# A change to a kernel

A Trainium2 kernel in Tile for eight cores. Each change is traced through the code before it is run; then its result is given, and at the end why.

## The inputs

From the reference program:

~~~python
kernel_name = 'mk_prb_d1_jaxref_r4_1e84d6'
_drawn_inputs = setup_float32
def setup_float32(seed: int=0):
    np.random.seed(seed)
    _w = jnp.asarray
    def _L0_attn_setup():
        import jax, jax.numpy as jnp
        import numpy as np
        N_HEADS = 16
        HEAD_DIM = 64
        ROPE_THETA = 10000.0
        EPS = 1e-06
        def _rmsnorm(x, w):
            rms = jnp.sqrt(jnp.mean(jnp.square(x), axis=-1, keepdims=True) + EPS)
            return x / rms * w
        def _rope(x, cos, sin):
            x1, x2 = jnp.split(x, 2, axis=-1)
            return jnp.concatenate([x1 * cos - x2 * sin, x1 * sin + x2 * cos], axis=-1)
        key = jax.random.key(0)
        ks = jax.random.split(key, 3)
        B, T, C = (2, 512, 256)
        x = jax.random.normal(ks[0], (B, T, C), dtype=jnp.float32)
        wqkv = jax.random.normal(ks[1], (3 * N_HEADS * HEAD_DIM, C), dtype=jnp.float32) * C ** (-0.5)
        wo = jax.random.normal(ks[2], (C, N_HEADS * HEAD_DIM), dtype=jnp.float32) * (N_HEADS * HEAD_DIM) ** (-0.5)
        q_norm_w = jnp.ones((HEAD_DIM,), dtype=jnp.float32)
        k_norm_w = jnp.ones((HEAD_DIM,), dtype=jnp.float32)
        return {'x': x, 'wqkv': wqkv, 'wo': wo, 'q_norm_w': q_norm_w, 'k_norm_w': k_norm_w}
    _L0_attn_in = _L0_attn_setup()
    def _L0_ffn_setup():
        import jax, jax.numpy as jnp
        import numpy as np
        B, S, H, E = (2, 2048, 256, 8)
        SCALE = 0.5
        key = jax.random.key(0)
        k1, k2 = jax.random.split(key)
        x = jax.random.normal(k1, (B, S, H), dtype=jnp.float32)
        gate_w = jax.random.normal(k2, (E, H), dtype=jnp.float32) * 0.02
        coeff = SCALE * (1.0 + 0.05 * jnp.arange(E, dtype=jnp.float32))
        expert_w = coeff[:, None, None] * jnp.eye(H, dtype=jnp.float32)
        return {'x': x, 'gate_w': gate_w, 'expert_w': expert_w}
    _L0_ffn_in = _L0_ffn_setup()
    _d = {'L0_attn_x': _L0_attn_in['x'], 'L0_attn_wqkv': _L0_attn_in['wqkv'], 'L0_attn_wo': _L0_attn_in['wo'], 'L0_attn_q_norm_w': _L0_attn_in['q_norm_w'], 'L0_attn_k_norm_w': _L0_attn_in['k_norm_w'], 'L0_ffn_gate_w': _L0_ffn_in['gate_w'], 'L0_ffn_expert_w': _L0_ffn_in['expert_w']}
    _x0 = _d['L0_attn_x']
    _d['L0_attn_x'] = jax.random.normal(jax.random.fold_in(jax.random.key(0), 1), (16, 512, 256), dtype=_x0.dtype)
    del _x0
    return _d
def setup_float32(seed=0):
    import zlib
    import numpy as np
    out = dict(_drawn_inputs(seed))
    spreads = {'L0_attn_q_norm_w': (1.0, 0.6), 'L0_attn_k_norm_w': (1.0, 0.6)}
    factors = {}
    for name, (base, spread) in spreads.items():
        noise = np.random.default_rng([zlib.crc32(name.encode()), seed]).standard_normal(out[name].shape)
        drawn = base * np.exp(spread * noise) if base else spread * noise
        out[name] = jnp.asarray(drawn.astype(out[name].dtype))
    for name, factor in factors.items():
        out[name] = (out[name] * factor).astype(out[name].dtype)
    return out
def setup_inputs():
    return {k: jnp.asarray(v).astype(jnp.bfloat16) for k, v in setup_float32(0).items()}
~~~

## The kernel

This version passes the check below.

~~~python
import numpy as np
import ml_dtypes
import concourse.bass as bass
import concourse.tile as tile
from concourse import mybir
from concourse.libnrt import (
    PhysicalAddress,
    get_dma_mask_from_physical,
    logical_to_physical_core_id,
)
from concourse.kernels.custom_comms.operand import DstId, remote_transfer
BF = mybir.dt.bfloat16
F32 = mybir.dt.float32
AF = mybir.ActivationFunctionType
OP = mybir.AluOpType
AX = mybir.AxisListType
PL = mybir.EngineType.Pool
SP = mybir.EngineType.SP
ALLC = ("core_a", "core_b", "hbm")
def input_shard_spec():
    return {"L0_attn_x": (ALLC, None, None)}
def _consts():
    inv_freq = (1.0 / (10000.0 ** (np.arange(0, 64, 2, dtype=np.float32) / 64))).astype(np.float32)
    ang = np.arange(512, dtype=np.float32)[None, :] * inv_freq[:, None]
    cos = np.tile(np.cos(ang), (4, 1))
    sin = np.concatenate([-np.sin(ang), np.sin(ang)] * 2, axis=0)
    ident = np.eye(128)
    blk = np.kron(np.eye(2), np.ones((64, 64)))
    sel = np.zeros((128, 8, 16))
    for j in range(8):
        for h in range(2):
            sel[h * 64:(h + 1) * 64, j, j * 2 + h] = 1.0
    nat = np.zeros((128, 128))
    swp = np.zeros((128, 128))
    for d in range(128):
        nat[d % 64, d] = 1.0
        swp[(d % 64) ^ 32, d] = 1.0
    prm = np.zeros((128, 128))
    for d in range(128):
        prm[d ^ 32, d] = 1.0
    parts = dict(ident=ident, blk=blk, prm=prm, sel=sel.reshape(128, 128), nat=nat, swp=swp, cos=cos, sin=sin)
    off, cols = {}, 0
    for k, v in parts.items():
        off[k] = (cols, cols + v.shape[1])
        cols += v.shape[1]
    return np.concatenate(list(parts.values()), axis=1).astype(np.float32).astype(ml_dtypes.bfloat16), off, cols
def kernel(tc, ins, outs):
    nc = tc.nc
    out = outs[0]
    x = ins["L0_attn_x"]
    wqkv = ins["L0_attn_wqkv"]
    wo = ins["L0_attn_wo"]
    qnw = ins["L0_attn_q_norm_w"]
    knw = ins["L0_attn_k_norm_w"]
    gw = ins["L0_ffn_gate_w"]
    ew = ins["L0_ffn_expert_w"]
    c_np, coff, ccols = _consts()
    cbf = nc.inline_tensor(c_np, name="cbf")
    bs_np = np.zeros((16, 4, 128), np.float32)
    for j in range(4):
        for h in range(2):
            bs_np[j * 2 + h, j, h * 64:(h + 1) * 64] = 1.0
    cbs = nc.inline_tensor(bs_np.reshape(16, 512).astype(ml_dtypes.bfloat16), name="cbs")
    c2_np = np.concatenate([np.triu(np.ones((128, 128)), 1), np.ones((128, 128))], axis=1).astype(np.float32)
    c2d = nc.inline_tensor(c2_np.astype(ml_dtypes.bfloat16), name="c2d")
    io_np = np.concatenate([
        np.tile(np.arange(8), 8), np.tile(np.arange(8) * 128, 8), np.repeat(np.arange(15), 8),
    ]).astype(np.float32)
    iod = nc.inline_tensor(np.ascontiguousarray(np.tile(io_np[None, :], (128, 1))), name="iod")
    V_, A_, G_ = nc.vector, nc.scalar, nc.gpsimd
    with (
        tc.sbuf_pool(name="cst", bufs=1) as cst,
        tc.sbuf_pool(name="wrk", bufs=2) as wrk,
        tc.psum_pool(name="psc", bufs=2) as psc,
        tc.psum_pool(name="pmm", bufs=2) as pmm,
        tc.psum_pool(name="pav", bufs=2) as pav,
    ):
        xs = cst.tile([128, 8, 256], BF, name="xs")
        xv = x[:, :, :].rearrange("b (i p) c -> p (b i) c", p=128)
        cb = cst.tile([128, ccols], BF, name="cb")
        C = {k: cb[:, a:b_] for k, (a, b_) in coff.items()}
        idn = C["ident"]
        wT = cst.tile([128, 2, 3072], BF, name="wT")
        woT = cst.tile([128, 8, 256], BF, name="woT")
        wcol = cst.tile([64, 2], BF, name="wcol")
        nc.sync.dma_start(out=xs[:, 0:4, :], in_=xv[:, 0:4, :])
        nc.scalar.dma_start(out=cb[:], in_=cbf[:, :])
        bsel = cst.tile([16, 4, 128], BF, name="bsel")
        nc.gpsimd.dma_start(out=bsel[:], in_=cbs[:, :].rearrange("p (j d) -> p j d", j=4))
        nc.gpsimd.dma_start(out=wcol[:, 0:1], in_=qnw[:].rearrange("(p o) -> p o", o=1))
        nc.gpsimd.dma_start(out=wcol[:, 1:2], in_=knw[:].rearrange("(p o) -> p o", o=1))
        nc.scalar.dma_start(out=xs[:, 4:8, :], in_=xv[:, 4:8, :])
        nc.scalar.preload_act_table_set("natural_log_exp_and_others")
        for a, b_ in ((0, 256), (256, 1024)):
            for w in range(3):
                nc.sync.dma_start_transpose(out=wT[:, :, w * 1024 + a:w * 1024 + b_], in_=wqkv[w * 1024 + a:w * 1024 + b_, :])
        nc.sync.dma_start_transpose(out=woT[:], in_=wo[:, :])
        ewT = cst.tile([128, 2, 2048], BF, name="ewT")
        nc.sync.dma_start_transpose(out=ewT[:], in_=ew[:, :, :].rearrange("e f c -> (e f) c"))
        c2 = cst.tile([128, 256], BF, name="c2")
        iot = cst.tile([128, 248], F32, name="iot")
        gwn = cst.tile([8, 256], BF, name="gwn")
        nc.gpsimd.dma_start(out=c2[:], in_=c2d[:, :])
        nc.gpsimd.dma_start(out=iot[:], in_=iod[:, :])
        nc.gpsimd.dma_start(out=gwn[:], in_=gw[:, :])
        wrm = cst.tile([128, 512], BF, name="wrm")
        V_.memset(wrm[:], 0.0)
        xg = nc.dram_tensor("xg", [1920, 256], BF, kind="Internal")
        yg = nc.dram_tensor("yg", [1920, 256], BF, kind="Internal")
        nc.gpsimd.dma_start(out=xg[:, :].rearrange("(a p) c -> p a c", p=128),
                            in_=wrm[:, 0:256].rearrange("p (o c) -> p o c", o=1).broadcast_to([128, 15, 256]))
        def warm(n):
            for _ in range(n):
                ps = pav.tile([128, 512], F32, name="wps", tag="av")
                nc.tensor.matmul(ps[:], wrm[:, 0:128], wrm[:], start=True, stop=True)
        xn = cst.tile([128, 8, 256], BF, name="xn")
        xr = cst.tile([128, 8, 256], F32, name="xr")
        mv = cst.tile([128, 8, 2], F32, name="mv")
        rstd = cst.tile([128, 8], F32, name="rstd")
        r1 = cst.tile([128, 8], F32, name="r1")
        nmr = cst.tile([128, 8], F32, name="nmr")
        eps5 = cst.tile([128, 1], F32, name="eps5")
        eps6 = cst.tile([128, 1], F32, name="eps6")
        V_.memset(eps5[:], 1e-5)
        V_.memset(eps6[:], 1e-6)
        xnT = [cst.tile([128, 2, 512], BF, name=f"xnT{b}") for b in range(2)]
        def ln_bn(i):
            st = wrk.tile([128, 6], F32, name="st", bufs=4)
            V_.bn_stats(st[:], xs[:, i, :])
            V_.bn_aggr(mv[:, i, :], st[:])
        def ln_rstd(b):
            s = slice(4 * b, 4 * b + 4)
            A_.activation(rstd[:, s], mv[:, s, 1], AF.Ln, bias=eps5[:])
            A_.activation(rstd[:, s], rstd[:, s], AF.Exp, scale=-0.5)
        def ln_xn(i):
            V_.tensor_scalar(xn[:, i, :], xs[:, i, :], mv[:, i, 0:1], rstd[:, i:i + 1], OP.subtract, OP.mult)
        def ln_t(b):
            pt = pmm.tile([128, 2, 4, 128], BF, name="pt", tag="mm")
            for i in range(4):
                for k in range(2):
                    nc.tensor.transpose(pt[:, k, i, :], xn[:, 4 * b + i, k * 128:(k + 1) * 128], idn)
            pv = pt[:].rearrange("p k i t -> p k (i t)")
            A_.copy(xnT[b][:, 0, :], pv[:, 0, :])
            V_.tensor_copy(xnT[b][:, 1, :], pv[:, 1, :])
        def xresid(b):
            s = slice(4 * b, 4 * b + 4)
            V_.tensor_scalar(r1[:, s], rstd[:, s], 1.0, None, OP.add)
            V_.tensor_tensor(nmr[:, s], mv[:, s, 0], rstd[:, s], OP.mult)
            for i in range(4 * b, 4 * b + 4):
                V_.tensor_scalar(xr[:, i, :], xs[:, i, :], r1[:, i:i + 1], nmr[:, i:i + 1], OP.mult, OP.subtract)
        tC = cst.tile([128, 2, 512], BF, name="tC")
        tS = cst.tile([128, 2, 512], BF, name="tS")
        wcf = cst.tile([128, 4], F32, name="wcf")
        def ropetab():
            ps = pmm.tile([128, 4], F32, name="ps", tag="mm")
            nc.tensor.matmul(ps[:, 0:2], C["nat"][0:64, :], wcol[:], start=True, stop=True)
            nc.tensor.matmul(ps[:, 2:4], C["swp"][0:64, :], wcol[:], start=True, stop=True)
            V_.tensor_copy(wcf[:], ps[:])
        def ropetab2():
            for w in range(2):
                V_.tensor_scalar(tC[:, w, :], C["cos"], wcf[:, w:w + 1], None, OP.mult)
                V_.tensor_scalar(tS[:, w, :], C["sin"], wcf[:, 2 + w:3 + w], None, OP.mult)
        Vt = [cst.tile([128, 4, 16, 65], BF, name=f"V{b}") for b in range(2)]
        for b in range(2):
            G_.memset(Vt[b][:, :, :, 64:65], 1.0)
        oT = [cst.tile([128, 8, 4, 128], BF, name=f"oT{b}") for b in range(2)]
        y = [cst.tile([128, 4, 256], BF, name=f"y{b}") for b in range(2)]
        BATCH = [[0], [1], [2], [3, 4], [5, 6], [7, 8], [9, 10], [11, 12], [13, 14], [15]]
        PEB = (0, 1, 2, 3, 4)
        WHERE = {u: (i, m) for i, us in enumerate(BATCH) for m, u in enumerate(us)}
        rd = nc.dram_tensor("rd", [10, 16, 512], BF, kind="Internal")
        T = {}
        def proj_qk(u, w, eng=None, sq=False):
            b, hp = u // 8, u % 8
            if w == 0:
                T["qk", u] = wrk.tile([128, 2, 512], BF, name="qk", bufs=8)
                T["qs", u] = wrk.tile([128, 2, 512], BF, name="qs", bufs=8)
            qk = T["qk", u]
            o = w * 1024 + hp * 128
            ps = pmm.tile([128, 512], F32, name="ps", tag="mm")
            for k in range(2):
                nc.tensor.matmul(ps[:], wT[:, k, o:o + 128], xnT[b][:, k, :], start=(k == 0), stop=(k == 1))
            if eng is V_:
                V_.tensor_copy(qk[:, w, :], ps[:])
            else:
                A_.copy(qk[:, w, :], ps[:])
            if sq:
                if w == 0:
                    T["sq", u] = wrk.tile([128, 2, 512], BF, name="sq", bufs=6)
                A_.activation(T["sq", u][:, w, :], ps[:], AF.Square)
        def swap(u):
            qk, qs = T["qk", u], T["qs", u]
            for h in range(2):
                for f in range(2):
                    d0, s0 = h * 64 + f * 32, h * 64 + (1 - f) * 32
                    nc.sync.dma_start(out=qs[d0:d0 + 32], in_=qk[s0:s0 + 32])
        def square(u, eng=None, w=None):
            qk = T["qk", u]
            if ("sq", u) not in T:
                T["sq", u] = wrk.tile([128, 2, 512], BF, name="sq", bufs=6)
            sl = slice(0, 2) if w is None else slice(w, w + 1)
            (eng or G_).tensor_tensor(T["sq", u][:, sl], qk[:, sl], qk[:, sl], OP.mult)
        def perm(u):
            for w in range(2):
                T["pq", u, w] = pav.tile([128, 512], F32, name="pq", tag="av")
                nc.tensor.matmul(T["pq", u, w][:], C["prm"], T["qk", u][:, w, :], start=True, stop=True)
        def rope3_pe(u):
            qk, qs = T["qk", u], T["qs", u]
            for w in range(2):
                V_.tensor_tensor(qs[:, w, :], T["pq", u, w][:], tS[:, w, :], OP.mult)
            V_.tensor_tensor(qk[:], qk[:], tC[:], OP.mult)
            V_.tensor_tensor(qk[:], qk[:], qs[:], OP.add)
        def proj_v(u, eng=None):
            b, hp = u // 8, u % 8
            o = 2048 + hp * 128
            ps = pmm.tile([128, 4, 128], F32, name="ps", tag="mm")
            for si in range(4):
                for k in range(2):
                    nc.tensor.matmul(ps[:, si, :], xnT[b][:, k, si * 128:(si + 1) * 128], wT[:, k, o:o + 128], start=(k == 0), stop=(k == 1))
            dst = Vt[b][:, :, 2 * hp:2 * hp + 2, 0:64]
            src = ps[:].rearrange("p i (h d) -> p i h d", h=2)
            if eng is V_:
                V_.tensor_copy(dst, src)
            else:
                A_.copy(dst, src)
        def stats(bt):
            us = BATCH[bt]
            n = len(us)
            sel = C["sel"].rearrange("p (j m) -> p j m", j=8)
            ps = pmm.tile([16, 512], F32, name="ps", tag="mm")
            for m, u in enumerate(us):
                for w in range(2):
                    nc.tensor.matmul(ps[:], sel[:, m * 2 + w, :], T["sq", u][:, w, :], start=(m == 0 and w == 0), stop=(m == n - 1 and w == 1))
            rc_ = wrk.tile([16, 512], BF, name="rcmp", bufs=3)
            A_.activation(ps[:], ps[:], AF.Ln, bias=eps6[0:16], scale=1.0 / 64)
            A_.activation(rc_[:], ps[:], AF.Exp, scale=-0.5)
            if bt in PEB:
                T["rc", bt] = rc_
                return
            rr = wrk.tile([128, 2, 2, 512], BF, name="rr", bufs=3)
            T["rr", bt] = rr
            nc.sync.dma_start(out=rd[bt, 0:4 * n], in_=rc_[0:4 * n, :])
        def stats_load(bt):
            n = len(BATCH[bt])
            rr = T["rr", bt]
            rdv = rd[bt].rearrange("(j h o) t -> h o j t", h=2, o=1)
            for h in range(2):
                nc.sync.dma_start(out=rr[h * 64:(h + 1) * 64, 0:n].rearrange("q m w t -> q (m w) t"),
                                  in_=rdv[h][:, 0:2 * n].broadcast_to([64, 2 * n, 512]))
        ROPE_POOL = ()
        def rope3(u):
            qk, qs = T["qk", u], T["qs", u]
            (G_ if u in ROPE_POOL else V_).tensor_tensor(qk[:], qk[:], tC[:], OP.mult)
            V_.tensor_tensor(qs[:], qs[:], tS[:], OP.mult)
            V_.tensor_tensor(qk[:], qk[:], qs[:], OP.add)
        def rotmul(u):
            T["rot", u] = wrk.tile([128, 2, 512], BF, name="rot", bufs=3)
            bt, m = WHERE[u]
            if bt in PEB:
                for w in range(2):
                    ps = pav.tile([128, 512], F32, name="bps", tag="av")
                    nc.tensor.matmul(ps[:], bsel[:, m * 2 + w, :], T["rc", bt][:], start=True, stop=True)
                    V_.tensor_tensor(T["rot", u][:, w, :], T["qk", u][:, w, :], ps[:], OP.mult)
                return
            V_.tensor_tensor(T["rot", u][:], T["qk", u][:], T["rr", bt][:, m], OP.mult)
        SOFF = {0: 0, 1: 512, 3: 896, 2: 1024}
        RND = ((0,), (1, 3), (2,))
        def scores(u, r):
            rot = T["rot", u]
            S = psc.tile([128, 2, 512], F32, name="S")
            T["S", u, r] = S
            base = SOFF[RND[r][0]]
            for si in RND[r]:
                w = 512 - 128 * si
                o = SOFF[si] - base
                for h in range(2):
                    h_ = slice(64 * h, 64 * h + 64)
                    nc.tensor.matmul(S[:, h, o:o + w], rot[h_, 1, si * 128:(si + 1) * 128], rot[h_, 0, si * 128:512], start=True, stop=True)
        def expo(u, r):
            if r == 0:
                T["P", u] = wrk.tile([128, 2, 1280], BF, name="P", bufs=3)
            pt = T["P", u]
            S = T.pop(("S", u, r))
            base = SOFF[RND[r][0]]
            tot = sum(512 - 128 * si for si in RND[r])
            A_.activation(pt[:, :, base:base + tot], S[:, :, 0:tot], AF.Exp, scale=0.125)
            if r == 1:
                d = pt[:, :, 512:1280].rearrange("p h (k c) -> p h k c", k=2)[:, :, :, 0:128]
                G_.affine_select(d, d, [[0, 2], [0, 2], [1, 128]], OP.is_ge, 0.0, base=0, channel_multiplier=-1)
            else:
                d = pt[:, :, base:base + 128]
                G_.affine_select(d, d, [[0, 2], [1, 128]], OP.is_ge, 0.0, base=0, channel_multiplier=-1)
        def av(u, tp):
            b, hp = u // 8, u % 8
            pt = T["P", u]
            ps = pav.tile([128, 2, 2, 65], F32, name="av")
            for t2 in range(2):
                ti = tp * 2 + t2
                for h in range(2):
                    for si in range(ti + 1):
                        c = SOFF[si] + (ti - si) * 128
                        nc.tensor.matmul(ps[:, t2, h, :], pt[:, h, c:c + 128], Vt[b][:, si, hp * 2 + h, :], start=(si == 0), stop=(si == ti))
            rc = wrk.tile([128, 2, 2, 1], F32, name="rc", bufs=4)
            V_.reciprocal(rc[:], ps[:, :, :, 64:65])
            if tp == 0:
                T["ot", u] = wrk.tile([128, 4, 128], BF, name="ot", bufs=4)
            V_.tensor_tensor(T["ot", u][:, 2 * tp:2 * tp + 2, :].rearrange("p i (h d) -> p i h d", h=2),
                             ps[:, :, :, 0:64], rc[:].broadcast_to([128, 2, 2, 64]), OP.mult)
        def oproj_t(u, eng=None, pool=None):
            b, hp = u // 8, u % 8
            pt = (pool or pmm).tile([128, 4, 128], BF, name="pt", tag="av" if pool is pav else "mm")
            for ti in range(4):
                nc.tensor.transpose(pt[:, ti, :], T["ot", u][:, ti, :], idn)
            if eng is V_:
                V_.tensor_copy(oT[b][:, hp], pt[:])
            else:
                A_.copy(oT[b][:, hp], pt[:])
        def oproj_m(b, ti):
            ps = pmm.tile([128, 256], F32, name="ps", tag="mm")
            for e in range(8):
                nc.tensor.matmul(ps[:], oT[b][:, e, ti, :], woT[:, e, :], start=(e == 0), stop=(e == 7))
            V_.tensor_tensor(y[b][:, ti, :], ps[:], xr[:, b * 4 + ti, :], OP.add)
        def oproj_part(b, ti, acc, e0, e1):
            for e in range(e0, e1):
                nc.tensor.matmul(acc, oT[b][:, e, ti, :], woT[:, e, :], start=(e == 0), stop=(e == 7))
        gwT = cst.tile([128, 2, 8], BF, name="gwT")
        oh = cst.tile([128, 8, 8], BF, name="oh")
        posi = cst.tile([128, 8], mybir.dt.uint32, name="posi")
        eidi = cst.tile([1, 16], mybir.dt.int32, name="eidi")
        V_.memset(eidi[:], 0)
        cum = [cst.tile([128, 16], F32, name=f"cum{i}") for i in range(4)]
        for t_ in cum:
            V_.memset(t_[:, 0:8], 0.0)
        xgT = cst.tile([128, 2, 1920], BF, name="xgT")
        yb = cst.tile([128, 15, 256], BF, name="yb")
        mo = cst.tile([128, 8, 256], BF, name="mo")
        def b8(ap, n, axis):
            if axis == 2:
                return ap.rearrange("p (i o) -> p i o", o=1).broadcast_to([ap.shape[0], ap.shape[1], n])
            return ap.rearrange("p (o e) -> p o e", o=1).broadcast_to([ap.shape[0], n, ap.shape[1]])
        def gate_w():
            pt = pmm.tile([128, 2, 8], BF, name="pt", tag="mm")
            for k in range(2):
                nc.tensor.transpose(pt[:, k, :], gwn[:, k * 128:(k + 1) * 128], idn[0:8, 0:8])
            V_.tensor_copy(gwT[:], pt[:])
        def gate_s():
            ps = pmm.tile([128, 8, 8], F32, name="ps", tag="mm")
            for i in range(8):
                for k in range(2):
                    nc.tensor.matmul(ps[:, i, :], xnT[i // 4][:, k, (i % 4) * 128:(i % 4 + 1) * 128], gwT[:, k, :], start=(k == 0), stop=(k == 1))
            mx = wrk.tile([128, 8], F32, name="mx", bufs=1)
            V_.tensor_reduce(mx[:], ps[:], AX.X, OP.max)
            lt = wrk.tile([128, 8, 8], F32, name="lt", bufs=1)
            V_.tensor_tensor(lt[:], ps[:], b8(mx[:], 8, 2), OP.is_lt)
            io3 = iot[:, 0:64].rearrange("p (i e) -> p i e", i=8)
            V_.scalar_tensor_tensor(lt[:], lt[:], 100.0, io3, OP.mult, OP.add)
            V_.tensor_reduce(mx[:], lt[:], AX.X, OP.min)
            V_.tensor_tensor(oh[:], io3, b8(mx[:], 8, 2), OP.is_equal)
        def gate_p():
            ps = pmm.tile([128, 9, 8], F32, name="ps", tag="mm")
            ohf = oh[:].rearrange("p i e -> p (i e)")
            nc.tensor.matmul(ps[:, 0:8, :], c2[:, 0:128], ohf, start=True, stop=False)
            for d in range(1, 8):
                nc.tensor.matmul(ps[:, d:8, :], c2[:, 128:256], ohf[:, 0:64 - 8 * d], start=False, stop=(d == 7))
            for i in range(8):
                nc.tensor.matmul(ps[:, 8, :], c2[:, 128:256], ohf[:, 8 * i:8 * i + 8], start=(i == 0), stop=(i == 7))
            t1 = wrk.tile([128, 8, 8], F32, name="t1", bufs=1)
            V_.tensor_tensor(t1[:], ps[:, 8, :].rearrange("p (e o) -> p e o", o=1).broadcast_to([128, 8, 8]),
                             iot[:, 64:128].rearrange("p (e j) -> p e j", e=8), OP.is_gt)
            V_.tensor_reduce(cum[0][:, 8:16], t1[:], AX.X, OP.add)
            for d in range(3):
                o = 1 << d
                V_.tensor_tensor(cum[d + 1][:, 8:16], cum[d][:, 8:16], cum[d][:, 8 - o:16 - o], OP.add)
            base = wrk.tile([128, 8], F32, name="base", bufs=1)
            V_.tensor_tensor(base[:], cum[3][:, 8:16], cum[0][:, 8:16], OP.subtract)
            V_.tensor_scalar(base[:], base[:], 128.0, None, OP.mult)
            V_.tensor_tensor(t1[:], ps[:, 0:8, :], b8(base[:], 8, 1), OP.add)
            V_.tensor_tensor(t1[:], t1[:], oh[:], OP.mult)
            pf = wrk.tile([128, 8], F32, name="pf", bufs=1)
            V_.tensor_reduce(pf[:], t1[:], AX.X, OP.add)
            V_.tensor_copy(posi[:], pf[:])
            t2 = wrk.tile([1, 15, 8], F32, name="t2", bufs=1)
            V_.tensor_tensor(t2[:], b8(cum[3][0:1, 8:16], 15, 1), iot[0:1, 128:248].rearrange("p (j e) -> p j e", j=15), OP.is_le)
            ef = wrk.tile([1, 15], F32, name="ef", bufs=1)
            V_.tensor_reduce(ef[:], t2[:], AX.X, OP.add)
            V_.tensor_scalar(eidi[:, 0:15], ef[:], 7.0, 256.0, OP.min, OP.mult)
        SC = []
        def scatter(i):
            d = G_.indirect_dma_start(out=xg[:, :], out_offset=bass.IndirectOffsetOnAxis(ap=posi[:, i:i + 1], axis=0), in_=xn[:, i, :], in_offset=None)
            for p in SC:
                tc.declare_no_dep(d.ins, p.ins, reason="token rows go to distinct slots")
            SC.append(d)
        def xg_load():
            d = nc.sync.dma_start_transpose(out=xgT[:], in_=xg[:, :])
            for p in SC:
                tc.add_manual_dep(d.ins, p.ins.name, mybir.DependencyInfo(mybir.DependencyClass.Sync, mybir.DependencyReason.DATA), reason="slots filled")
        EID = []
        def moe_ids():
            _, vals = nc.values_load_multi_w_load_instructions(
                eidi[0:1, 0:16], engines=[mybir.EngineType.PE], min_val=0, max_val=1792,
                skip_runtime_bounds_check_because="the expert index was clamped to 7 before it was scaled by 256")
            EID.extend(vals)
        def moe_mm(j0, eng=None):
            n = min(2, 15 - j0)
            ps = pmm.tile([128, 2, 256], F32, name="ps", tag="mm")
            for q in range(n):
                j = j0 + q
                r = EID[j]
                for k in range(2):
                    nc.tensor.matmul(ps[:, q, :], xgT[:, k, j * 128:(j + 1) * 128], ewT[:, k, bass.ds(r, 256)], start=(k == 0), stop=(k == 1))
            if eng is V_:
                V_.tensor_copy(yb[:, j0:j0 + n, :], ps[:, 0:n, :])
            else:
                A_.copy(yb[:, j0:j0 + n, :], ps[:, 0:n, :])
        def yg_store():
            nc.sync.dma_start(out=yg[:, :].rearrange("(j p) c -> p j c", p=128), in_=yb[:])
        def gather(i):
            G_.indirect_dma_start(out=mo[:, i, :], out_offset=None, in_=yg[:, :], in_offset=bass.IndirectOffsetOnAxis(ap=posi[:, i:i + 1], axis=0))
        def moe_add(b):
            V_.tensor_tensor(xr[:, 4 * b:4 * b + 4, :], xr[:, 4 * b:4 * b + 4, :], mo[:, 4 * b:4 * b + 4, :], OP.add)
        ENGS = {mybir.EngineType.PE, mybir.EngineType.Activation, mybir.EngineType.DVE, PL, SP}
        recv = nc.dram_tensor("recv", [2, 7, 512, 256], BF, kind="Internal")
        ov2 = out[:, :, :].rearrange("(r b) t c -> b r t c", b=2)
        same = all(
            logical_to_physical_core_id(lg, 0, trn_type="TRN2") == logical_to_physical_core_id(lg, 1, trn_type="TRN2")
            for lg in range(128)
        )
        n_arm = 128 if same else 512
        pieces = [(0, 0, 4), (1, 0, 2), (1, 2, 2)]
        PROJ = {2: [5, 6], 3: [7, 8]}
        PROJ.update({u: [u + 5] for u in range(4, 11)})
        PROJV = {2: [2, 3], 3: [4, 5]}
        PROJV.update({u: [u + 2] for u in range(4, 14)})
        STAT = {3: 4, 4: 5, 6: 6, 8: 7, 10: 8, 11: 9}
        FILL = {u: [] for u in range(2, 16)}
        FILL[2] += [gate_w]
        FILL[3] += [gate_s]
        FILL[4] += [gate_p]
        for i in range(8):
            FILL[5 + i // 4] += [lambda i=i: scatter(i)]
        FILL[6] += [lambda: xresid(0), xg_load]
        FILL[7] += [lambda: xresid(1)]
        for q in range(8):
            FILL[8 + q // 3] += [lambda q=q: moe_mm(2 * q, None if q % 2 else V_)]
        FILL[10] += [yg_store]
        FILL[7] += [moe_ids]
        for i in range(8):
            FILL[11 + i // 4] += [lambda i=i: gather(i)]
        FILL[12] += [lambda: moe_add(0), lambda: oproj_m(0, 0), lambda: oproj_m(0, 1)]
        FILL[13] += [lambda: moe_add(1), lambda: oproj_m(0, 2), lambda: oproj_m(0, 3)]
        def step(u):
            pj = PROJ.get(u, [])
            scores(u, 1)
            expo(u, 0)
            if u == 2:
                stats(3)
            if u in STAT:
                stats(STAT[u])
            if u < 15:
                rotmul(u + 1)
            for v in pj:
                proj_qk(v, 0)
            av(u - 1, 0)
            if u + 2 < 16:
                rope3(u + 2)
            expo(u, 1)
            scores(u, 2)
            for v in pj:
                proj_qk(v, 1)
                swap(v)
                square(v)
            if u in STAT and STAT[u] not in PEB:
                stats_load(STAT[u])
            if u == 2:
                for i in range(4, 8):
                    ln_xn(i)
            av(u - 1, 1)
            if u < 15:
                scores(u + 1, 0)
            expo(u, 2)
            for v in PROJV.get(u, []):
                proj_v(v, V_)
            if u == 2:
                ln_t(1)
            oproj_t(u - 2)
            for f in FILL.get(u, []):
                f()
        with tc.manual_schedule(engines=ENGS):
            warm(12)
            for i in range(4):
                ln_bn(i)
            ln_rstd(0)
            ropetab()
            warm(2)
            for i in range(4):
                ln_xn(i)
            ln_t(0)
            proj_qk(0, 0)
            ropetab2()
            proj_qk(0, 1, V_)
            perm(0)
            square(0, V_, 0)
            square(0, V_, 1)
            proj_qk(1, 0)
            proj_qk(1, 1)
            swap(1)
            stats(0)
            rope3_pe(0)
            square(1, V_)
            proj_qk(2, 0, None, True)
            rotmul(0)
            stats(1)
            ln_bn(4)
            proj_qk(2, 1, None, True)
            swap(2)
            scores(0, 0)
            scores(0, 1)
            expo(0, 0)
            proj_v(0, V_)
            rope3(1)
            expo(0, 1)
            stats(2)
            scores(0, 2)
            rotmul(1)
            proj_qk(3, 0, None, True)
            expo(0, 2)
            scores(1, 0)
            scores(1, 1)
            expo(1, 0)
            proj_qk(3, 1, None, True)
            swap(3)
            rope3(2)
            av(0, 0)
            proj_qk(4, 0, None, True)
            expo(1, 1)
            scores(1, 2)
            rotmul(2)
            av(0, 1)
            expo(1, 2)
            scores(2, 0)
            proj_qk(4, 1, None, True)
            swap(4)
            proj_v(1, V_)
            ln_bn(5)
            ln_bn(6)
            ln_bn(7)
            ln_rstd(1)
            rope3(3)
            for u in range(2, 9):
                step(u)
        with tc.collective(replica_groups=[list(range(8))], shared_outs=[recv[:, :, :, :]], sems=len(pieces)) as cc:
            def send(k):
                b, t0, nt = pieces[k]
                src = y[b][:, t0:t0 + nt, :]
                tk = slice(t0 * 128, (t0 + nt) * 128)
                nc.sync.dma_start(out=ov2[b, 0, tk].rearrange("(i p) c -> p i c", p=128), in_=src)
                for arm in tc.SwitchCoreId([PL, SP], n=n_arm):
                    lg = arm.logical
                    r = lg % 8
                    if r:
                        p0 = logical_to_physical_core_id(lg - r, arm.node_id_4 & 1, trn_type="TRN2")
                        pa = PhysicalAddress.from_phys(p0)
                        mask = get_dma_mask_from_physical(arm.pa.phys, p0)
                        cc.remote_dma_fused([
                            remote_transfer(
                                dst_ids=[DstId(rid=pa.rid, pnc=pa.pnc)],
                                dma_engine_mask=mask,
                                remote_sem=cc.sems[k].sem,
                                src=src,
                                dst=recv[b, r - 1, tk, :].rearrange("(i p) c -> p i c", p=128),
                            )
                        ])
                    else:
                        if k == 0:
                            cc.wait_entry_barrier(synchronizes=[recv[:, :, :, :]])
                        tot = 0
                        for r2 in range(1, 8):
                            ph = logical_to_physical_core_id(lg + r2, arm.node_id_4 & 1, trn_type="TRN2")
                            tot += bin(get_dma_mask_from_physical(ph, arm.pa.phys)).count("1")
                        cc.wait_inc(cc.sems[k], tot, acquire=[recv[b, :, tk]])
                        nc.sync.dma_start(out=ov2[b, 1:8, tk], in_=recv[b, :, tk])
            with tc.manual_schedule(engines=ENGS):
                for u in range(9, 16):
                    step(u)
                    if u == 13:
                        send(0)
                av(15, 0)
                oproj_t(14)
                accs = [pmm.tile([128, 256], F32, name="ps", tag="mm")[:] for _ in range(2)]
                Sx = psc.tile([128, 2, 512], F32, name="S")
                accs += [Sx[:, h, 0:256] for h in range(2)]
                av(15, 1)
                for ti in range(4):
                    oproj_part(1, ti, accs[ti], 0, 7)
                oproj_t(15, None, pav)
                for ti in range(4):
                    oproj_part(1, ti, accs[ti], 7, 8)
                    V_.tensor_tensor(y[1][:, ti, :], accs[ti], xr[:, 4 + ti, :], OP.add)
                    if ti % 2:
                        send(1 + ti // 2)
~~~

## The check

Each version is built for the chip and then run in the instruction-level simulator with its race detector on. The run must end, and the outputs must be finite and agree with the reference within bounds. A version can fail by a data race, a semaphore race, a deadlock, NaN or inf, wrong values, a read of memory that it has not written, or a refusal by the build. The simulator fills memory that was never written with NaN and refuses most reads of bytes that still belong to an earlier tile. Tile gives a tile its slot at its first write; tiles of one tag take their slots in the order in which the code first writes them, while other ready work may be reordered; a deadlock over slots is found when the kernel is built.

## Change 1, to the kernel above

~~~diff
--- before.py
+++ after.py
@@ -16,6 +16,8 @@
 AX = mybir.AxisListType
 PL = mybir.EngineType.Pool
 SP = mybir.EngineType.SP
+DEN_LO = 1e-18
+DEN_HI = 1e32
 ALLC = ("core_a", "core_b", "hbm")
 def input_shard_spec():
     return {"L0_attn_x": (ALLC, None, None)}
@@ -94,9 +96,7 @@
         for a, b_ in ((0, 256), (256, 1024)):
             for w in range(3):
                 nc.sync.dma_start_transpose(out=wT[:, :, w * 1024 + a:w * 1024 + b_], in_=wqkv[w * 1024 + a:w * 1024 + b_, :])
-        nc.sync.dma_start_transpose(out=woT[:], in_=wo[:, :])
         ewT = cst.tile([128, 2, 2048], BF, name="ewT")
-        nc.sync.dma_start_transpose(out=ewT[:], in_=ew[:, :, :].rearrange("e f c -> (e f) c"))
         c2 = cst.tile([128, 256], BF, name="c2")
         iot = cst.tile([128, 248], F32, name="iot")
         gwn = cst.tile([8, 256], BF, name="gwn")
@@ -168,7 +168,7 @@
         BATCH = [[0], [1], [2], [3, 4], [5, 6], [7, 8], [9, 10], [11, 12], [13, 14], [15]]
         PEB = (0, 1, 2, 3, 4)
         WHERE = {u: (i, m) for i, us in enumerate(BATCH) for m, u in enumerate(us)}
-        rd = nc.dram_tensor("rd", [10, 16, 512], BF, kind="Internal")
+        rd = nc.dram_tensor("rd", [64, 512], BF, kind="Internal")
         T = {}
         def proj_qk(u, w, eng=None, sq=False):
             b, hp = u // 8, u % 8
@@ -226,27 +226,26 @@
         def stats(bt):
             us = BATCH[bt]
             n = len(us)
-            sel = C["sel"].rearrange("p (j m) -> p j m", j=8)
             ps = pmm.tile([16, 512], F32, name="ps", tag="mm")
             for m, u in enumerate(us):
                 for w in range(2):
-                    nc.tensor.matmul(ps[:], sel[:, m * 2 + w, :], T["sq", u][:, w, :], start=(m == 0 and w == 0), stop=(m == n - 1 and w == 1))
-            rc_ = wrk.tile([16, 512], BF, name="rcmp", bufs=3)
+                    nc.tensor.matmul(ps[:], C["sel"][:, (m * 2 + w) * 16:(m * 2 + w + 1) * 16], T["sq", u][:, w, :], start=(m == 0 and w == 0), stop=(m == n - 1 and w == 1))
+            rc_ = wrk.tile([16, 512], BF, name="rcmp", bufs=4)
             A_.activation(ps[:], ps[:], AF.Ln, bias=eps6[0:16], scale=1.0 / 64)
             A_.activation(rc_[:], ps[:], AF.Exp, scale=-0.5)
-            if bt in PEB:
-                T["rc", bt] = rc_
-                return
-            rr = wrk.tile([128, 2, 2, 512], BF, name="rr", bufs=3)
-            T["rr", bt] = rr
-            nc.sync.dma_start(out=rd[bt, 0:4 * n], in_=rc_[0:4 * n, :])
+            T["rc", bt] = rc_
+            r0 = 4 * us[0]
+            if bt not in PEB:
+                T["rr", bt] = wrk.tile([128, 2, 2, 512], BF, name="rr", bufs=3)
+                nc.sync.dma_start(out=rd[r0:r0 + 4 * n], in_=rc_[0:4 * n, :])
         def stats_load(bt):
-            n = len(BATCH[bt])
+            us = BATCH[bt]
+            n, r0 = len(us), 4 * us[0]
             rr = T["rr", bt]
-            rdv = rd[bt].rearrange("(j h o) t -> h o j t", h=2, o=1)
+            rdv = rd[r0:r0 + 4 * n].rearrange("(j h o) t -> h o j t", h=2, o=1)
             for h in range(2):
                 nc.sync.dma_start(out=rr[h * 64:(h + 1) * 64, 0:n].rearrange("q m w t -> q (m w) t"),
-                                  in_=rdv[h][:, 0:2 * n].broadcast_to([64, 2 * n, 512]))
+                                  in_=rdv[h].broadcast_to([64, 2 * n, 512]))
         ROPE_POOL = ()
         def rope3(u):
             qk, qs = T["qk", u], T["qs", u]
@@ -259,7 +258,7 @@
             if bt in PEB:
                 for w in range(2):
                     ps = pav.tile([128, 512], F32, name="bps", tag="av")
-                    nc.tensor.matmul(ps[:], bsel[:, m * 2 + w, :], T["rc", bt][:], start=True, stop=True)
+                    nc.tensor.matmul(ps[:], bsel[:, m * 2 + w, :], T["rc", bt][0:16, :], start=True, stop=True)
                     V_.tensor_tensor(T["rot", u][:, w, :], T["qk", u][:, w, :], ps[:], OP.mult)
                 return
             V_.tensor_tensor(T["rot", u][:], T["qk", u][:], T["rr", bt][:, m], OP.mult)
@@ -300,12 +299,12 @@
                     for si in range(ti + 1):
                         c = SOFF[si] + (ti - si) * 128
                         nc.tensor.matmul(ps[:, t2, h, :], pt[:, h, c:c + 128], Vt[b][:, si, hp * 2 + h, :], start=(si == 0), stop=(si == ti))
-            rc = wrk.tile([128, 2, 2, 1], F32, name="rc", bufs=4)
-            V_.reciprocal(rc[:], ps[:, :, :, 64:65])
+            rc = rcs[:, u, tp, :].rearrange("p (i h o) -> p i h o", i=2, o=1)
+            V_.reciprocal(rc, ps[:, :, :, 64:65])
             if tp == 0:
                 T["ot", u] = wrk.tile([128, 4, 128], BF, name="ot", bufs=4)
             V_.tensor_tensor(T["ot", u][:, 2 * tp:2 * tp + 2, :].rearrange("p i (h d) -> p i h d", h=2),
-                             ps[:, :, :, 0:64], rc[:].broadcast_to([128, 2, 2, 64]), OP.mult)
+                             ps[:, :, :, 0:64], rc.broadcast_to([128, 2, 2, 64]), OP.mult)
         def oproj_t(u, eng=None, pool=None):
             b, hp = u // 8, u % 8
             pt = (pool or pmm).tile([128, 4, 128], BF, name="pt", tag="av" if pool is pav else "mm")
@@ -418,8 +417,80 @@
             G_.indirect_dma_start(out=mo[:, i, :], out_offset=None, in_=yg[:, :], in_offset=bass.IndirectOffsetOnAxis(ap=posi[:, i:i + 1], axis=0))
         def moe_add(b):
             V_.tensor_tensor(xr[:, 4 * b:4 * b + 4, :], xr[:, 4 * b:4 * b + 4, :], mo[:, 4 * b:4 * b + 4, :], OP.add)
+        rcs = cst.tile([128, 16, 2, 4], F32, name="rcs")
+        mine = cst.tile([128, 2], BF, name="mine")
+        every = cst.tile([128, 8, 2], BF, name="every")
+        flag = cst.tile([1, 1], mybir.dt.int32, name="flag")
+        def guard_mine():
+            rf = rcs[:].rearrange("p u t k -> p (u t k)")
+            V_.tensor_reduce(mine[:, 0:1], rf, AX.X, OP.max)
+            mn = wrk.tile([128, 1], F32, name="mn", bufs=1)
+            V_.tensor_reduce(mn[:], rf, AX.X, OP.min)
+            V_.tensor_scalar(mine[:, 1:2], mn[:], -1.0, None, OP.mult)
+        def guard_flag():
+            mx8 = wrk.tile([128, 2], BF, name="mx8", bufs=1)
+            V_.tensor_reduce(mx8[:], every[:].rearrange("p r w -> p w r"), AX.X, OP.max)
+            pt = pmm.tile([1, 2, 128], BF, name="pt", tag="mm")
+            for w in range(2):
+                nc.tensor.transpose(pt[:, w, :], mx8[:, w:w + 1], idn)
+            g = wrk.tile([1, 4], F32, name="g", bufs=1)
+            V_.tensor_reduce(g[:, 0:2], pt[:], AX.X, OP.max)
+            V_.tensor_scalar(g[:, 2:3], g[:, 0:1], 1.0 / DEN_LO, None, OP.is_le)
+            V_.tensor_scalar(g[:, 3:4], g[:, 1:2], -1.0 / DEN_HI, None, OP.is_le)
+            V_.tensor_tensor(g[:, 2:3], g[:, 2:3], g[:, 3:4], OP.mult)
+            V_.tensor_scalar(flag[:], g[:, 2:3], -1.0, 1.0, OP.mult, OP.add)
+        def exact_unit(b, hp):
+            qk = wrk.tile([128, 2, 512], BF, name="qk", bufs=8)
+            qs = wrk.tile([128, 2, 512], BF, name="qs", bufs=8)
+            sq = wrk.tile([128, 2, 512], BF, name="sq", bufs=6)
+            rb = wrk.tile([128, 2, 512], BF, name="rot", bufs=3)
+            for w in range(2):
+                ps = pmm.tile([128, 512], F32, name="ps", tag="mm")
+                for k in range(2):
+                    nc.tensor.matmul(ps[:], wT[:, k, w * 1024 + hp * 128:w * 1024 + hp * 128 + 128], xnT[b][:, k, :], start=(k == 0), stop=(k == 1))
+                A_.activation(sq[:, w, :], ps[:], AF.Square)
+                A_.copy(qk[:, w, :], ps[:])
+                pq = pav.tile([128, 512], F32, name="pq", tag="av")
+                nc.tensor.matmul(pq[:], C["prm"], qk[:, w, :], start=True, stop=True)
+                V_.tensor_tensor(qs[:, w, :], pq[:], tS[:, w, :], OP.mult)
+                ss = pmm.tile([128, 512], F32, name="ps", tag="mm")
+                nc.tensor.matmul(ss[:], C["blk"], sq[:, w, :], start=True, stop=True)
+                A_.activation(ss[:], ss[:], AF.Ln, bias=eps6[:], scale=1.0 / 64)
+                A_.activation(rb[:, w, :], ss[:], AF.Exp, scale=-0.5)
+            V_.tensor_tensor(qk[:], qk[:], tC[:], OP.mult)
+            V_.tensor_tensor(qk[:], qk[:], qs[:], OP.add)
+            V_.tensor_tensor(qk[:], qk[:], rb[:], OP.mult)
+            ot = wrk.tile([128, 4, 128], BF, name="ot", bufs=4)
+            for h in range(2):
+                h_ = slice(64 * h, 64 * h + 64)
+                for ti in range(4):
+                    W = 128 * (ti + 1)
+                    S = psc.tile([128, 2, 512], F32, name="S")
+                    nc.tensor.matmul(S[:, 0, 0:W], qk[h_, 0, W - 128:W], qk[h_, 1, 0:W], start=True, stop=True)
+                    sc = wrk.tile([128, 512], F32, name="sc", bufs=2)
+                    V_.tensor_copy(sc[:, 0:W], S[:, 0, 0:W])
+                    G_.affine_select(sc[:, W - 128:W], sc[:, W - 128:W], [[-1, 128]], OP.is_ge, -1e30, base=0, channel_multiplier=1)
+                    nm = wrk.tile([128, 1], F32, name="nm", bufs=2)
+                    V_.tensor_reduce(nm[:], sc[:, 0:W], AX.X, OP.max)
+                    V_.tensor_scalar(nm[:], nm[:], -0.125, None, OP.mult)
+                    pe = wrk.tile([128, 2, 1280], BF, name="P", bufs=3)
+                    A_.activation(pe[:, 0, 0:W], sc[:, 0:W], AF.Exp, bias=nm[:], scale=0.125)
+                    pt = pmm.tile([128, 4, 128], BF, name="pt", tag="mm")
+                    for si in range(ti + 1):
+                        nc.tensor.transpose(pt[:, si, :], pe[:, 0, si * 128:(si + 1) * 128], idn)
+                    pT = pe[:, 1, 0:512].rearrange("p (s t) -> p s t", s=4)
+                    V_.tensor_copy(pT[:, 0:ti + 1, :], pt[:, 0:ti + 1, :])
+                    ps = pav.tile([128, 65], F32, name="av")
+                    for si in range(ti + 1):
+                        nc.tensor.matmul(ps[:], pT[:, si, :], Vt[b][:, si, 2 * hp + h, :], start=(si == 0), stop=(si == ti))
+                    rc = wrk.tile([128, 2, 2, 1], F32, name="rc", bufs=4)
+                    V_.reciprocal(rc[:, 0, 0], ps[:, 64:65])
+                    V_.tensor_scalar(ot[:, ti, h * 64:h * 64 + 64], ps[:, 0:64], rc[:, 0, 0], None, OP.mult)
+            T["ot", 8 * b + hp] = ot
+            oproj_t(8 * b + hp)
         ENGS = {mybir.EngineType.PE, mybir.EngineType.Activation, mybir.EngineType.DVE, PL, SP}
         recv = nc.dram_tensor("recv", [2, 7, 512, 256], BF, kind="Internal")
+        recv2 = nc.dram_tensor("recv2", [2, 7, 512, 256], BF, kind="Internal")
         ov2 = out[:, :, :].rearrange("(r b) t c -> b r t c", b=2)
         same = all(
             logical_to_physical_core_id(lg, 0, trn_type="TRN2") == logical_to_physical_core_id(lg, 1, trn_type="TRN2")
@@ -434,7 +505,8 @@
         STAT = {3: 4, 4: 5, 6: 6, 8: 7, 10: 8, 11: 9}
         FILL = {u: [] for u in range(2, 16)}
         FILL[2] += [gate_w]
-        FILL[3] += [gate_s]
+        FILL[3] += [gate_s, lambda: nc.sync.dma_start_transpose(out=woT[:], in_=wo[:, :])]
+        FILL[4] += [lambda: nc.sync.dma_start_transpose(out=ewT[:], in_=ew[:, :, :].rearrange("e f c -> (e f) c"))]
         FILL[4] += [gate_p]
         for i in range(8):
             FILL[5 + i // 4] += [lambda i=i: scatter(i)]
@@ -548,8 +620,8 @@
             rope3(3)
             for u in range(2, 9):
                 step(u)
-        with tc.collective(replica_groups=[list(range(8))], shared_outs=[recv[:, :, :, :]], sems=len(pieces)) as cc:
-            def send(k):
+        with tc.collective(replica_groups=[list(range(8))], shared_outs=[recv[:, :, :, :], recv2[:, :, :, :], every[:]], sems=2 * len(pieces) + 1) as cc:
+            def send(k, dst=recv, sm=0):
                 b, t0, nt = pieces[k]
                 src = y[b][:, t0:t0 + nt, :]
                 tk = slice(t0 * 128, (t0 + nt) * 128)
@@ -565,20 +637,24 @@
                             remote_transfer(
                                 dst_ids=[DstId(rid=pa.rid, pnc=pa.pnc)],
                                 dma_engine_mask=mask,
-                                remote_sem=cc.sems[k].sem,
+                                remote_sem=cc.sems[sm + k].sem,
                                 src=src,
-                                dst=recv[b, r - 1, tk, :].rearrange("(i p) c -> p i c", p=128),
+                                dst=dst[b, r - 1, tk, :].rearrange("(i p) c -> p i c", p=128),
                             )
                         ])
                     else:
-                        if k == 0:
+                        if sm + k == 0:
                             cc.wait_entry_barrier(synchronizes=[recv[:, :, :, :]])
                         tot = 0
                         for r2 in range(1, 8):
                             ph = logical_to_physical_core_id(lg + r2, arm.node_id_4 & 1, trn_type="TRN2")
                             tot += bin(get_dma_mask_from_physical(ph, arm.pa.phys)).count("1")
-                        cc.wait_inc(cc.sems[k], tot, acquire=[recv[b, :, tk]])
-                        nc.sync.dma_start(out=ov2[b, 1:8, tk], in_=recv[b, :, tk])
+                        cc.wait_inc(cc.sems[sm + k], tot, acquire=[dst[b, :, tk]])
+                        nc.sync.dma_start(out=ov2[b, 1:8, tk], in_=dst[b, :, tk])
+            def guard_share():
+                sem = cc.sems[2 * len(pieces)]
+                cc.remote_dma_broadcast_einops(every[:], mine[:], remote_sem=sem, repeat="R p f -> S p R f")
+                cc.wait_inc(sem, 16, acquire=[every[:]])
             with tc.manual_schedule(engines=ENGS):
                 for u in range(9, 16):
                     step(u)
@@ -590,6 +666,8 @@
                 Sx = psc.tile([128, 2, 512], F32, name="S")
                 accs += [Sx[:, h, 0:256] for h in range(2)]
                 av(15, 1)
+                guard_mine()
+                guard_share()
                 for ti in range(4):
                     oproj_part(1, ti, accs[ti], 0, 7)
                 oproj_t(15, None, pav)
@@ -598,3 +676,13 @@
                     V_.tensor_tensor(y[1][:, ti, :], accs[ti], xr[:, 4 + ti, :], OP.add)
                     if ti % 2:
                         send(1 + ti // 2)
+            guard_flag()
+            unsafe = nc.values_load(flag[0:1, 0:1], min_val=0, max_val=1)
+            with tc.If(unsafe):
+                for b in range(2):
+                    for hp in range(8):
+                        exact_unit(b, hp)
+                    for ti in range(4):
+                        oproj_m(b, ti)
+                for k in range(len(pieces)):
+                    send(k, recv2, len(pieces))
~~~

### Trace

1. The hunks in order.
 - Constants: `DEN_LO`, `DEN_HI`.
 - Prologue: the loads of `woT` and `ewT` leave it.
 - `rd`: from [10,16,512] to [64,512].
 - `stats` and `stats_load`: `sel` sliced by columns, `rcmp` with 4 slots, rows of `rd` from `4 * us[0]`.
 - `rotmul`: `[0:16, :]`, the same bytes.
 - `av`: reciprocals go to the constant tile `rcs`.
 - New tiles `rcs`, `mine`, `every`, `flag`; new functions `guard_mine`, `guard_flag`, `exact_unit` (tags qk, qs, sq, rot, ot, P, rc, mm, av, S, sc, nm).
 - `recv2`; the `woT` load in FILL[3] and the `ewT` load in FILL[4].
 - Collective: three shared outputs, 7 semaphores; `send` takes `dst` and `sm`; `guard_share` is new.
 - Tail: the guard calls, `values_load`, and `tc.If` around a recomputation with three more sends.

2. Do the moved loads still precede their readers? `woT` is first read by `oproj_m(0, 0)` in FILL[12] and is written in FILL[3]. `ewT` is first read by `moe_mm(0)` in FILL[8] and is written in FILL[4]. Both are traced before the reads, so Tile puts waits on them. All DMA transposes (wT, woT, ewT, xgT) are issued from `nc.sync`. The Trainium skill's DMA page says that transposing streams corrupt each other when they come from different queues; here there is one. Transposes next to remote writes are the other hazard. The last transpose, `xg_load`, is at u=6, and its result is read at u=8. The first send is at u=13. Each core's sends therefore follow its own transposes. A peer's send may arrive earlier only if the entry barrier lets it, and that barrier lies inside the collective, opened after step 8. No new transpose falls after it.

3. `rd` rows. The batches outside PEB are 5 to 9. Batch 5 is [7, 8]: r0 = 28, n = 2, rows 28 to 35. Batch 6 is [9, 10]: rows 36 to 43. Batch 9 is [15]: r0 = 60, n = 1, rows 60 to 63, the last row of 64. All are disjoint. `stats_load` splits 4n rows as `(j h o)` with h=2, o=1, so j = 2n and row = 2j + h. The selector writes column `j * 2 + h`, and slice (m*2+w)*16 equals the former `sel[:, j, :]` with j = m*2+w. `rdv[h]` is [1, 2n, 512] and is broadcast to 64. The layout is unchanged and fully written before it is read.

4. `rcs` coverage. `rcs[:, u, tp, :]` is [128,4], rearranged to [128,2,2,1]. That matches `ps[:, :, :, 64:65]`. `av` is called with u=0 in the prologue, u-1 = 1 to 14 in steps 2 to 15, and 15 at the end, each with tp 0 and 1. That is 16*2*4 = 128 columns, all written. `guard_mine` follows `av(15, 1)` in program order and runs on the same engine. The Trainium skill warns that program order alone does not make a Vector read after a Vector write safe; the semaphores here are Tile's, and Tile tracks the tile.

5. Legality of the guard operands. `mine[:, 0:1]` is a BF16 output of a max reduction. Nothing is summed, so there is no accumulation that loses precision. Both columns of `mine` are written before the broadcast: column 0 by the max, column 1 by `-mn`. In `guard_flag`, `every` viewed as p w r reduces to [128,2]. The transpose input is [128,1] and the output [1,128] in BF16, the same dtype as the input, at byte offsets 0 and 256 of one bank with unit step and even length. The PSUM page's rule for 2-byte transposes is met. `g[:, 0:2]` is written first, then columns 2 and 3. Each is read only after that.

6. Flag value. Denominators are sums of exp(0.125*score) over at most 512 keys. q and k are RMS-normalised, then scaled by weights exp(0.6n). To leave the window a reciprocal must exceed 1e18 (exponent below about -41) or fall under 1e-32 (exponent above about +73). Scores of a few units stay far inside. Then is_le gives 1 and 1, the product is 1, and flag = -1 + 1 = 0. The branch is not taken in the run, and the flag comes from shared data, so all cores agree. If the branch were taken wrongly, the recomputed output would be the same function anyway.

7. The share. `every` is first written by peers. Could that hit live bytes? `every` is the only tile of its tag in the `cst` pool, which is opened first and stays open, so no earlier tile owns those bytes and nothing reads them before `wait_inc(sem, 16, acquire=[every[:]])`. Semaphore index 2*3 = 6 is the seventh of 7, used for nothing else. How do 16 increments arise? Eight senders sharing 16 engines over eight destinations gives two each, 8*2 = 16. The body of `remote_dma_broadcast_einops` is not printed, so this count is plausible but not proved. If each sender raised it by more, the wait could pass early. This stays the largest open point.

8. Entry barrier. Core r=0 calls `wait_entry_barrier` when `sm + k == 0`, still only in `send(0)`, with `synchronizes=[recv]`. Its broadcast comes later in program order, on engines in manual schedule. `every` and `recv2` have no earlier local access that a peer write could race with. Whether the builder demands them in `synchronizes` is not shown.

9. Waiting cycles. Core 0 waits in `send(0)` for pieces that the other seven send at u=13 before any `wait_inc` of theirs. All eight then broadcast before waiting on semaphore 6. Then sends 1 and 2 go out. No core waits before its own send, so no cycle closes.

10. PSUM slots at the end. `accs` hold both mm slots and one S slot; `oproj_t(15, None, pav)` takes the av tag. `guard_mine` takes no PSUM. `guard_flag`'s pt takes mm after the `accs` reads, which precede it. In `exact_unit` each mm, av and S tile is consumed before the second next of its tag is first written. At most `ps` and `ss` overlap, with two slots. No block is met.

11. `exact_unit` operands, since it is built. `C["blk"]` is in `cb`. `qk[h_, 0, W-128:W]` and `qk[h_, 1, 0:W]` share partitions, K=64, and N ≤ 512 lands in one bank. GpSimd touches only `sc` in SBUF. `rc[:, 0, 0]` is [128,1]. No Vector operation has two PSUM inputs. `pT` reads only blocks 0..ti, which are just written.

12. SBUF bytes per partition. Constant tiles before: about 114176; `rcs` 512 and three tiles of 32 make 114784. Work: qk 16384, qs 16384, sq 12288, rr 12288, rcmp 4096, rot 6144, P 15360, ot 4096, rc 128, small ones 1280, `sc` 4096, and mn, mx8, g, nm 160. That is 92704. The total 207488 is under about 208 KiB, with about 5,300 to spare.

13. The branch. `tc.If(unsafe)` holds nested `SwitchCoreId` and waits on semaphores 3 to 5, which nobody raises when it is skipped, and nobody waits for outside it. Whether the builder accepts a bare value as condition and the nesting is not printed.

14. Weighing. No fault was found in the printed lines. The riskiest new access is the read of `every`, closed by `cc.wait_inc(sem, 16, acquire=[every[:]])` if the count of 16 is the full one; next comes a build refusal of the branch. The forecast is that the version passes.

Verdict before the run: it passes the check (chance of passing: 66 in 100).

### Result

The version passed the check.

## Why change 1 passed

A near version deadlocked:

~~~text
concourse.bass_interp.DeadlockException: Deadlock detected!
Tile rcmp_516 (needed by I-518, InstActivation from kernel.py::253) is waiting for a slot of tag 'rcmp' (without tag= or offset=, a tile's tag is its name) of pool 'wrk' (bufs=3); all of that tag's slots are held by rcmp_299, rcmp_326, rcmp_370.
If the tiles on a line above must be live at the same time, raise bufs= for their tag or give some of them another tag.
Core 0, ins I-521, InstMatmult from kernel.py::285 deadlocked waiting for instruction I-518, InstActivation from kernel.py::253 to complete in instruction I-521
[cut]
~~~

From that version to this one (the hunks that bear on the fault; 12 others are left out):

~~~diff
--- before.py
+++ after.py
@@ -245,10 +227,10 @@
             us = BATCH[bt]
             n = len(us)
-            ps = pmm.tile([48, 512], F32, name="ps", tag="mm")
+            ps = pmm.tile([16, 512], F32, name="ps", tag="mm")
             for m, u in enumerate(us):
                 for w in range(2):
-                    nc.tensor.matmul(ps[:], selw[:, m * 2 + w, :], T["sq", u][:, w, :], start=(m == 0 and w == 0), stop=(m == n - 1 and w == 1))
-            rc_ = wrk.tile([48, 512], BF, name="rcmp", bufs=3)
-            A_.activation(ps[:], ps[:], AF.Ln, bias=eps6[0:48], scale=1.0 / 64)
+                    nc.tensor.matmul(ps[:], C["sel"][:, (m * 2 + w) * 16:(m * 2 + w + 1) * 16], T["sq", u][:, w, :], start=(m == 0 and w == 0), stop=(m == n - 1 and w == 1))
+            rc_ = wrk.tile([16, 512], BF, name="rcmp", bufs=4)
+            A_.activation(ps[:], ps[:], AF.Ln, bias=eps6[0:16], scale=1.0 / 64)
             A_.activation(rc_[:], ps[:], AF.Exp, scale=-0.5)
             T["rc", bt] = rc_
@@ -257,10 +239,4 @@
                 T["rr", bt] = wrk.tile([128, 2, 2, 512], BF, name="rr", bufs=3)
                 nc.sync.dma_start(out=rd[r0:r0 + 4 * n], in_=rc_[0:4 * n, :])
-        def stats_save(bt):
-            us = BATCH[bt]
-            n, r0, rc_ = len(us), 4 * us[0], T["rc", bt]
-            if bt in PEB:
-                nc.sync.dma_start(out=rd[r0:r0 + 4 * n], in_=rc_[0:4 * n, :])
-            nc.sync.dma_start(out=rw[r0:r0 + 4 * n], in_=rc_[32:32 + 4 * n, :])
         def stats_load(bt):
             us = BATCH[bt]
@@ -569,11 +542,6 @@
                 swap(v)
                 square(v)
-            if u == 2:
-                for bt in range(4):
-                    stats_save(bt)
-            if u in STAT:
-                if STAT[u] not in PEB:
-                    stats_load(STAT[u])
-                stats_save(STAT[u])
+            if u in STAT and STAT[u] not in PEB:
+                stats_load(STAT[u])
             if u == 2:
                 for i in range(4, 8):
~~~

The easiest place to break was the `rcmp` tag. Each `stats` call first writes a new `rcmp` tile, and that write needs a slot whose last reader has already been ordered before it.

The near version had 3 slots. In `step(2)` it ran `stats(3)` and only later looped `stats_save(bt)` over the first four batches. Those saves read the tiles of `stats(0)`, `stats(1)` and `stats(2)`, so all three were still held when the fourth was needed. The message says this: `rcmp_516` waits while `rcmp_299`, `rcmp_326` and `rcmp_370` hold the slots. Its Matmult I-521, likely a `bps` product in `rotmul(3)`, waits for the activation I-518. The rule is the message's: tiles live at the same time need that many slots. Tile found this while building, so no program existed.

The passing version removes `stats_save`. PEB tiles are now read last by `rotmul`, and the others by the store inside `stats` itself. `rotmul(0)` precedes `stats(1)`, and `rotmul(1)` and `rotmul(2)` precede `stats(3)`. `rcmp` also has `bufs=4`. By the printed order three slots would already suffice without the late saves, and the kernel before the change ran so; either repair alone is not run here. The pass settles nothing about the chip.

The trace in hindsight. No step decided it: step 1 named "`rcmp` with 4 slots", step 12 counted its bytes, and step 10 examined PSUM slots only, so the `rcmp` lifetimes were left untested.

Step 9, "No core waits before its own send", is false: the `else` arm of `send(0)` has `cc.wait_entry_barrier` and a copy dependent on `cc.wait_inc` ahead of that core's broadcast. The other seven send(0) pieces do not need that broadcast, so no cycle follows.

Step 13, "nobody waits for outside it", is false: announced counts are awaited at the kernel's end, and the join pads the skipped arm.

Step 7's count rested on a guess; a `repeat=` push adds 2 per sender, 16 in all. Steps 8 and 13 rested on unseen builder rules; the build's acceptance settles them.

To carry over. When a change adds a late reader of a rotating tile, count the tiles of that tag that must be live at the same time up to that reader and compare the count with `bufs`.
